# A change to a kernel

A Trainium2 kernel in Tile for eight cores. Each change is traced through the code before it is run; then its result is given, and at the end why.

## The inputs

From the reference program:

~~~python
kernel_name = 'mk_seq_preln_d1_jaxref_r4_123956'
~~~

The reference program's inputs, by name, type and shape, before any split over the cores:

~~~text
L0_attn_hidden_states: bfloat16 [2, 2048, 256]
L0_attn_Wq: bfloat16 [256, 256]
L0_attn_bq: bfloat16 [256]
L0_attn_Wqa: bfloat16 [256, 16]
L0_attn_bqa: bfloat16 [16]
L0_attn_Wk: bfloat16 [256, 256]
L0_attn_bk: bfloat16 [256]
L0_attn_Wka: bfloat16 [256, 16]
L0_attn_bka: bfloat16 [16]
L0_attn_Wt: bfloat16 [256, 256]
L0_attn_bt: bfloat16 [256]
L0_ffn_norm_weight: bfloat16 [256]
L0_ffn_router_w: bfloat16 [8, 256]
L0_ffn_sw1: bfloat16 [256, 1024]
L0_ffn_sb1: bfloat16 [1024]
L0_ffn_sw2: bfloat16 [1024, 256]
L0_ffn_sb2: bfloat16 [256]
L0_ffn_ew1: bfloat16 [8, 256, 1024]
L0_ffn_eb1: bfloat16 [8, 1024]
L0_ffn_ew2: bfloat16 [8, 1024, 256]
L0_ffn_eb2: bfloat16 [8, 256]
~~~

## The kernel

This version passes the check below.

~~~python
from contextlib import ExitStack
from concourse import mybir
from concourse.replica_groups import get_cc_xor_peer_info
import concourse.bass as bass
bf = mybir.dt.bfloat16
f32 = mybir.dt.float32
i16 = mybir.dt.int16
i32 = mybir.dt.int32
u32 = mybir.dt.uint32
ALU = mybir.AluOpType
ACT = mybir.ActivationFunctionType
AX = mybir.AxisListType
ENG = mybir.EngineType
def input_shard_spec():
    return {"L0_attn_hidden_states": ("core_a", ("core_b", "hbm"), None)}
def kernel(tc, ins, outs):
    nc = tc.nc
    out = outs[0]
    G = [list(range(8))]
    V, S, P, T = nc.vector, nc.scalar, nc.gpsimd, nc.tensor
    pid = V.partition_id()
    b4 = V.snap((pid // 4) * 4, min_val=0, max_val=4)
    b4s = S.snap((S.partition_id() // 4) * 4, min_val=0, max_val=4)
    x_in = ins["L0_attn_hidden_states"]
    def after(late, early):
        tc.add_manual_dep(late.ins, early.ins.name,
                          mybir.DependencyInfo(mybir.DependencyClass.Sync, mybir.DependencyReason.DATA), reason="pace")
    with ExitStack() as es:
        cp = es.enter_context(tc.sbuf_pool(name="const", bufs=1))
        wp = es.enter_context(tc.sbuf_pool(name="wts", bufs=1))
        sp = es.enter_context(tc.sbuf_pool(name="work", bufs=1))
        pacc = es.enter_context(tc.psum_pool(name="pacc", bufs=1))
        pmm = es.enter_context(tc.psum_pool(name="pmm", bufs=1))
        psm = es.enter_context(tc.psum_pool(name="psm", bufs=1))
        es.enter_context(tc.manual_schedule(engines={ENG.PE, ENG.SP, ENG.DVE, ENG.Activation, ENG.Pool}))
        turn = {"mm": 0, "sm": 0, "g": 0, "xga": 0}
        def ring(pool, shape, dt, name, n):
            turn[name] += 1
            return pool.tile(shape, dt, name=name, tag=f"{name}{turn[name] % n}")
        def mm(shape, dt=f32):
            return ring(pmm, shape, dt, "mm", 4)
        def sm(shape, dt=f32):
            return ring(psm, shape, dt, "sm", 2)
        def wt(name, shape):
            return wp.tile(shape, bf, name=name)
        bj = cp.tile([128, 10], f32, name="bj")
        V.memset(bj[:], 0.0)
        V.tensor_copy(bj[:, 8:9], bj[:, bass.ds(b4, 1)])
        kd = "(k p) n -> p k n"
        xb = sp.tile([128, 4, 256], bf, name="xb")
        xsrc = x_in[0].rearrange("(p a) d -> p a d", a=4)
        Wq, Wk, Wt_ = wt("Wq", [128, 2, 256]), wt("Wk", [128, 2, 256]), wt("Wt", [128, 2, 256])
        Wqa, Wka = wt("Wqa", [128, 2, 16]), wt("Wka", [128, 2, 16])
        nc.sync.dma_start(out=xb[:, 0:2], in_=xsrc[:, 0:2])
        nc.scalar.dma_start(out=Wq[:], in_=ins["L0_attn_Wq"][:, :].rearrange(kd, p=128))
        nc.sync.dma_start(out=xb[:, 2:4], in_=xsrc[:, 2:4])
        nc.scalar.dma_start(out=Wqa[:], in_=ins["L0_attn_Wqa"][:, :].rearrange(kd, p=128))
        nc.sync.dma_start(out=Wk[:], in_=ins["L0_attn_Wk"][:, :].rearrange(kd, p=128))
        vecs = wt("vecs", [128, 4, 2])
        nc.sync.dma_start(out=Wka[:], in_=ins["L0_attn_Wka"][:, :].rearrange(kd, p=128))
        for i, n in enumerate(("L0_attn_bq", "L0_attn_bk", "L0_ffn_norm_weight", "L0_attn_bt")):
            nc.sync.dma_start(out=vecs[:, i], in_=ins[n][:].rearrange("(k p) -> p k", p=128))
        nc.sync.dma_start(out=Wt_[:], in_=ins["L0_attn_Wt"][:, :].rearrange(kd, p=128))
        rw, rows = wt("rw", [8, 256]), wt("rows", [128, 2, 256])
        P.memset(rows[:], 0.0)
        nc.sync.dma_start(out=rw[:], in_=ins["L0_ffn_router_w"][:, :])
        for i, n in enumerate(("L0_attn_bq", "L0_attn_bt")):
            nc.sync.dma_start(out=rows[i:i + 1, 0], in_=ins[n][:].unsqueeze(0))
        nc.sync.dma_start(out=rows[0:1, 1], in_=ins["L0_ffn_sb2"][:].unsqueeze(0))
        sb1, eb1, eb2 = wt("sb1", [128, 8]), wt("eb1", [128, 8, 8]), wt("eb2", [8, 256])
        sw1, sw2 = wt("sw1", [128, 2, 1024]), wt("sw2", [128, 8, 256])
        w2r = "(p m) n -> p m n"
        early = wp.tile([128, 4, 2048], bf, name="ew_early", tag="ew_early")
        ew1 = [early[:, 2 * e].rearrange("p (k n) -> p k n", k=2) for e in range(2)]
        ew2 = [early[:, 2 * e + 1].rearrange("p (m n) -> p m n", m=8) for e in range(2)]
        ew1 += [wt(f"ew1_{e}", [128, 2, 1024])[:] for e in range(2, 8)]
        ew2 += [wt(f"ew2_{e}", [128, 8, 256])[:] for e in range(2, 8)]
        def load_big(t, src, gate):
            after(nc.sync.dma_start(out=t, in_=src), gate)
        def load_expert(e, which, gate):
            if which == 1:
                load_big(ew1[e], ins["L0_ffn_ew1"][e].rearrange(kd, p=128), gate)
            else:
                load_big(ew2[e], ins["L0_ffn_ew2"][e].rearrange(w2r, m=8), gate)
        onesb = cp.tile([128, 128], bf, name="onesb")
        P.memset(onesb[:], 1.0)
        identb = cp.tile([128, 128], bf, name="identb")
        P.affine_select(out=identb[:], in_=onesb[:], compare_op=ALU.is_equal, fill=0.0, base=0,
                        pattern=[[-1, 128]], channel_multiplier=1)
        cneg = cp.tile([128, 256], bf, name="cneg")
        P.memset(cneg[:], -1.0 / 256.0)
        Cm = cp.tile([128, 2, 256], bf, name="Cm")
        P.affine_select(out=Cm[:], in_=cneg[:].unsqueeze(1).to_broadcast([128, 2, 256]), compare_op=ALU.not_equal,
                        fill=255.0 / 256.0, base=0, pattern=[[128, 2], [-1, 256]], channel_multiplier=1)
        expo = cp.tile([128, 4], f32, name="expo")
        P.memset(expo[:], -0.5)
        mone = cp.tile([128, 4], f32, name="mone")
        P.memset(mone[:], -1.0)
        onesf = cp.tile([128, 128], f32, name="onesf")
        P.memset(onesf[:], 1.0)
        warm = cp.tile([128, 1], f32, name="warm")
        S.activation(warm[:], onesb[:, 0:1], ACT.Exp)
        S.copy(bj[:, 9:10], bj[:, bass.ds(b4s, 1)])
        st = sp.tile([128, 4, 6], f32, name="st")
        mv = sp.tile([128, 4, 2], f32, name="mv")
        rs1 = sp.tile([128, 4], f32, name="rs1")
        xT = sp.tile([128, 2, 512], bf, name="xT")
        def tr_w(W):
            pt = mm([128, 2, 256], bf)
            for ki in range(2):
                for ko in range(2):
                    T.transpose(pt[:, ko, ki * 128:(ki + 1) * 128], W[:, ki, ko * 128:(ko + 1) * 128], identb[:])
            return pt
        def center(W, transposed):
            pt = mm([128, 2, 256])
            for j in range(2):
                for k in range(2):
                    if transposed:
                        T.matmul(pt[:, j], lhsT=W[:, k, j * 128:(j + 1) * 128], rhs=Cm[:, k], start=(k == 0), stop=(k == 1))
                    else:
                        T.matmul(pt[:, j], lhsT=Cm[:, k, j * 128:(j + 1) * 128], rhs=W[:, k], start=(k == 0), stop=(k == 1))
            return pt
        def wtile(name):
            return wp.tile([128, 2, 256], bf, name=name)
        def proj(Wc, a, pt):
            for k in range(2):
                T.matmul(pt[:], lhsT=xT[:, k, a * 128:(a + 1) * 128], rhs=Wc[:, k], start=(k == 0), stop=(k == 1))
        def stats(a):
            V.bn_stats(out=st[:, a], in_=xb[:, a])
            V.bn_aggr(out=mv[:, a], in_=st[:, a])
        def xT_half(h):
            pt = mm([128, 2, 256], bf)
            for a in range(2):
                for k in range(2):
                    T.transpose(pt[:, k, a * 128:(a + 1) * 128], xb[:, 2 * h + a, k * 128:(k + 1) * 128], identb[:])
            return pt
        def warm_pe(n):
            pt = mm([128, 128])
            for _ in range(n):
                T.matmul(pt[:], lhsT=onesb[:], rhs=onesb[:], start=True, stop=True)
        warm_pe(17)
        p0 = xT_half(0)
        S.copy(xT[:, :, 0:256], p0[:])
        pWqT = center(Wq, True)
        WqTc = wtile("WqTc")
        S.copy(WqTc[:], pWqT[:])
        p1 = xT_half(1)
        ve1 = sp.tile([128, 4], f32, name="ve1")
        def bn(a):
            V.bn_stats(out=st[:, a], in_=xb[:, a])
        def ag(a):
            V.bn_aggr(out=mv[:, a], in_=st[:, a])
        bn(0)
        bn(1)
        ag(0)
        bn(2)
        ag(1)
        bn(3)
        ag(2)
        ag(3)
        V.tensor_scalar(out=ve1[:], in0=mv[:, :, 1], scalar1=1e-5, scalar2=None, op0=ALU.add)
        P.tensor_tensor(out=rs1[:], in0=ve1[:], in1=expo[:], op=ALU.pow)
        V.tensor_copy(xT[:, :, 256:512], p1[:])
        hm0 = cp.tile([128, 2, 16], f32, name="hm0")
        hm = cp.tile([128, 2, 16], f32, name="hm")
        P.affine_select(out=hm0[:], in_=onesf[:, :32].rearrange("p (k h) -> p k h", k=2), compare_op=ALU.is_ge, fill=0.0, base=0,
                        pattern=[[128, 2], [-16, 16]], channel_multiplier=1)
        P.affine_select(out=hm[:], in_=hm0[:], compare_op=ALU.is_ge, fill=0.0, base=15,
                        pattern=[[-128, 2], [16, 16]], channel_multiplier=-1)
        warm_pe(3)
        pf = sm([128, 2, 16])
        for ki in range(2):
            for ko in range(2):
                T.matmul(pf[:, ki], lhsT=WqTc[:, ko, ki * 128:(ki + 1) * 128], rhs=Wqa[:, ko], start=(ko == 0), stop=(ko == 1))
        Wqq = sp.tile([128, 2, 16], bf, name="Wqq")
        V.tensor_scalar(out=Wqq[:], in0=pf[:], scalar1=0.25, scalar2=None, op0=ALU.mult)
        pWqc = center(Wq, False)
        Wqc = wtile("Wqc")
        S.copy(Wqc[:], pWqc[:])
        triu = cp.tile([128, 128], bf, name="triu")
        P.affine_select(out=triu[:], in_=onesb[:], compare_op=ALU.is_gt, fill=0.0, base=0,
                        pattern=[[1, 128]], channel_multiplier=-1)
        iot = cp.tile([128, 256], i16, name="iot")
        P.iota(iot[:], pattern=[[1, 256]], base=0, channel_multiplier=0)
        reset = cp.tile([128, 4, 8], f32, name="reset")
        P.memset(reset[:], 1.0)
        P.memset(reset[:, :, 0:1], 0.0)
        xt = [sp.tile([128, 2, 512], bf, name=f"xt{a}") for a in range(4)]
        for a in range(4):
            P.memset(xt[a][:, :, 256:512], 0.0)
        io8 = cp.tile([128, 8, 8], f32, name="io8")
        P.iota(io8[:], pattern=[[0, 8], [1, 8]], base=0, channel_multiplier=0, allow_small_or_imprecise_dtypes=True)
        def score_mm(LT, W):
            ps = sm([128, 4, 16])
            for a in range(4):
                for k in range(2):
                    T.matmul(ps[:, a], lhsT=LT[:, k, a * 128:(a + 1) * 128], rhs=W[:, k], start=(k == 0), stop=(k == 1))
            return ps
        def b4h(ap):
            return ap.unsqueeze(1).to_broadcast([128, 4, 16])
        def soft_max(ps, tag, fill1, fill2, fill3):
            sc = sp.tile([128, 4, 16], f32, name="sc" + tag)
            V.tensor_tensor(out=sc[:], in0=ps[:], in1=rs1[:].unsqueeze(2).to_broadcast([128, 4, 16]), op=ALU.mult)
            m16 = sp.tile([128, 16], bf, name="m16" + tag)
            V.tensor_reduce(out=m16[:], in_=sc[:].rearrange("p a h -> p h a"), axis=AX.X, op=ALU.max)
            pT = sm([16, 128], bf)
            T.transpose(pT[:], m16[:], identb[:])
            fill1()
            nm = sp.tile([16, 1], bf, name="nm" + tag)
            V.tensor_reduce(out=nm[:], in_=pT[:], axis=AX.X, op=ALU.max, negate=True)
            pa = sm([128, 2, 3, 16])
            T.matmul(pa[:, :, 2], lhsT=nm[:].to_broadcast([16, 128]), rhs=identb[:16, :16].unsqueeze(1).to_broadcast([16, 2, 16]), start=True, stop=True)
            fill2()
            d = sp.tile([128, 4, 16], f32, name="d" + tag)
            V.tensor_tensor(out=d[:], in0=sc[:], in1=b4h(pa[:, 0, 2]), op=ALU.add)
            E = sp.tile([128, 4, 16], bf, name="E" + tag)
            S.activation(E[:], d[:], ACT.Exp)
            fill3()
            return E, pa
        def pool_send(E, pa, tok, tag):
            for j in range(2):
                for a in range(4):
                    T.matmul(pa[:, j, 0], lhsT=tok[:, a, j * 128:(j + 1) * 128], rhs=E[:, a], start=(a == 0), stop=(a == 3))
            for a in range(4):
                T.matmul(pa[:, :, 1], lhsT=onesb[:], rhs=E[:, a].unsqueeze(1).to_broadcast([128, 2, 16]), start=(a == 0), stop=(a == 3))
            t = sp.tile([128, 2, 3, 16], f32, name="t" + tag)
            V.tensor_tensor(out=t[:], in0=pa[:], in1=hm[:].unsqueeze(2).to_broadcast([128, 2, 3, 16]), op=ALU.mult)
            pay = sp.tile([128, 6], f32, name="pay" + tag)
            V.tensor_reduce(out=pay[:], in_=t[:].rearrange("p k j h -> p (k j) h"), axis=AX.X, op=ALU.add)
            al = sp.tile([128, 8, 6], f32, name="al" + tag)
            with tc.collective(replica_groups=G, shared_outs=[al[:]], sems=1) as cc:
                (recv,) = cc.sems
                inc = cc.remote_dma_broadcast_einops(al[:], pay[:], remote_sem=recv, repeat="R p f -> S p R f")
                cc.wait_inc(recv, inc, acquire=[al[:]])
            return al
        def combine(al, tag, scale=None):
            my = al[:, bass.ds(b4, 4), :].rearrange("p r (k j) -> p r k j", k=2)
            my_s = al[:, bass.ds(b4s, 4), :].rearrange("p r (k j) -> p r k j", k=2)
            M = sp.tile([128, 2], f32, name="M" + tag)
            first = V.tensor_reduce(out=M[:], in_=my[:, :, :, 2].rearrange("p r k -> p k r"), axis=AX.X, op=ALU.min)
            F2 = sp.tile([128, 4, 2], f32, name="F2" + tag)
            for k in range(2):
                S.activation(F2[:, :, k], my_s[:, :, k, 2], ACT.Exp, scale=-1.0, bias=M[:, k:k + 1])
            W = sp.tile([128, 4, 2, 2], f32, name="W" + tag)
            V.tensor_tensor(out=W[:], in0=my[:, :, :, 0:2], in1=F2[:].unsqueeze(3).to_broadcast([128, 4, 2, 2]), op=ALU.mult)
            R = sp.tile([128, 2, 2], f32, name="R" + tag)
            V.tensor_reduce(out=R[:], in_=W[:].rearrange("p r k j -> p k j r"), axis=AX.X, op=ALU.add)
            pr = sp.tile([128, 2], f32, name="pr" + tag)
            ri = sp.tile([128, 2], f32, name="ri" + tag)
            V.reciprocal(ri[:], R[:, :, 1])
            num = R[:, :, 0]
            if scale is not None:
                u = sp.tile([128, 2], f32, name="u" + tag)
                V.tensor_tensor(out=u[:], in0=num, in1=scale[:], op=ALU.mult)
                num = u[:]
            pr = sp.tile([128, 2], f32, name="pr" + tag)
            V.tensor_tensor(out=pr[:], in0=num, in1=ri[:], op=ALU.mult)
            return pr, first
        Qt = sp.tile([128, 4, 256], bf, name="Qt")
        Kt = sp.tile([128, 4, 256], bf, name="Kt")
        Wkc = wtile("Wkc")
        def evac_tok(eng, dst, a, pt):
            if eng is S:
                S.activation(dst[:, a], pt[:], ACT.Copy, scale=rs1[:, a:a + 1])
            else:
                V.tensor_scalar(out=dst[:, a], in0=pt[:], scalar1=rs1[:, a:a + 1], scalar2=None, op0=ALU.mult)
        ps = score_mm(xT, Wqq)
        pWkc = center(Wk, False)
        S.copy(Wkc[:], pWkc[:])
        def tok_tile(Wc, dst, a, eng):
            pt = mm([128, 256])
            proj(Wc, a, pt)
            return lambda: evac_tok(eng, dst, a, pt)
        late = []
        def fq1():
            tok_tile(Wqc, Qt, 0, S)()
            tok_tile(Wqc, Qt, 1, S)()
        def fq2():
            late.append(tok_tile(Wqc, Qt, 2, V))
            late.append(tok_tile(Wqc, Qt, 3, S))
        def fq3():
            for f in late:
                f()
        Eq, paq = soft_max(ps, "q", fq1, fq2, fq3)
        alq = pool_send(Eq, paq, Qt, "q")
        vecf = cp.tile([128, 4, 2], f32, name="vecf")
        V.tensor_copy(vecf[:], vecs[:])
        bqb = sp.tile([128, 2, 128], bf, name="bqb")
        btb = sp.tile([128, 2, 128], bf, name="btb")
        for k in range(2):
            P.tensor_scalar(out=bqb[:, k], in0=onesb[:], scalar1=vecf[:, 0, k:k + 1], scalar2=None, op0=ALU.mult)
            P.tensor_scalar(out=btb[:, k], in0=onesb[:], scalar1=vecf[:, 3, k:k + 1], scalar2=None, op0=ALU.mult)
        Wka25 = sp.tile([128, 2, 16], f32, name="Wka25")
        V.tensor_scalar(out=Wka25[:], in0=Wka[:], scalar1=0.25, scalar2=None, op0=ALU.mult)
        Wkab = sp.tile([128, 2, 16], f32, name="Wkab")
        V.tensor_tensor(out=Wkab[:], in0=Wka25[:], in1=vecf[:, 0].unsqueeze(2).to_broadcast([128, 2, 16]), op=ALU.mult)
        kT = sp.tile([128, 2, 512], bf, name="kT")
        for j in range(2):
            pt = mm([128, 512])
            for k in range(2):
                T.matmul(pt[:], lhsT=Wkc[:, k, j * 128:(j + 1) * 128], rhs=xT[:, k], start=(k == 0), stop=(k == 1))
            S.copy(kT[:, j], pt[:])
        pr1, g1 = combine(alq, "q")
        after(nc.sync.dma_start(out=sb1[:], in_=ins["L0_ffn_sb1"][:].rearrange("(p m) -> p m", m=8)), g1)
        after(nc.sync.dma_start(out=eb2[:], in_=ins["L0_ffn_eb2"][:, :]), g1)
        load_big(sw1[:], ins["L0_ffn_sw1"][:, :].rearrange(kd, p=128), g1)
        load_big(sw2[:], ins["L0_ffn_sw2"][:, :].rearrange(w2r, m=8), g1)
        Wa = sp.tile([128, 2, 16], bf, name="Wa")
        for k in range(2):
            V.scalar_tensor_tensor(out=Wa[:, k], in0=Wka25[:, k], scalar=pr1[:, k:k + 1], in1=Wkab[:, k], op0=ALU.mult, op1=ALU.add)
        for a in range(4):
            tok_tile(Wkc, Kt, a, S)()
        qT = sp.tile([128, 2, 512], bf, name="qT")
        def q_transposed(k):
            pt = mm([128, 512], bf)
            for a in range(4):
                T.transpose(pt[:, a * 128:(a + 1) * 128], Qt[:, a, k * 128:(k + 1) * 128], identb[:])
            S.activation(qT[:, k], pt[:], ACT.Identity, bias=vecf[:, 0, k:k + 1])
        q_transposed(0)
        warm_pe(6)
        ps = score_mm(kT, Wa)
        pq = sp.tile([128, 2], f32, name="pq")
        V.tensor_tensor(out=pq[:], in0=pr1[:], in1=vecf[:, 0], op=ALU.add)
        bkq = sp.tile([128, 2], f32, name="bkq")
        x1p = [pacc.tile([128, 2, 256], f32, name=f"x1p{h}") for h in range(2)]
        def x1(a):
            return x1p[a % 2][:, a // 2]
        def acc_mm(a, lhsT, rhs, start=False, stop=False):
            T.matmul(x1(a), lhsT=lhsT, rhs=rhs, start=start, stop=stop, skip_group_check=True)
        q_transposed(1)
        warm_pe(4)
        def fk1():
            for a in (0, 1):
                acc_mm(a, identb[:], xb[:, a], start=(a < 2))
            warm_pe(2)
        def fk2():
            for a in (2, 3):
                acc_mm(a, identb[:], xb[:, a], start=(a < 2))
            acc_mm(0, identb[:], Qt[:, 0])
        def fk3():
            V.tensor_tensor(out=bkq[:], in0=pq[:], in1=vecf[:, 1], op=ALU.mult)
        Ek, pak = soft_max(ps, "k", fk1, fk2, fk3)
        alk = pool_send(Ek, pak, Kt, "k")
        sb1f = cp.tile([128, 8], f32, name="sb1f")
        P.tensor_copy(sb1f[:], sb1[:])
        eoS = []
        for i in range(2):
            t = sp.tile([128, 2, 512], bf, name=f"eoS{i}")
            P.memset(t[:], 0.0)
            eoS.append(t)
        WqT, WtT = wtile("WqT"), wtile("WtT")
        p = tr_w(Wt_)
        S.copy(WtT[:], p[:])
        prw = sm([128, 2, 8], bf)
        for k in range(2):
            T.transpose(prw[:, k], rw[:, k * 128:(k + 1) * 128], identb[:8, :8])
        Rf = sp.tile([128, 2, 8], f32, name="Rf")
        V.tensor_tensor(out=Rf[:], in0=prw[:], in1=vecf[:, 2].unsqueeze(2).to_broadcast([128, 2, 8]), op=ALU.mult)
        def split(dst, src):
            V.tensor_copy(dst[:, :, 0:8], src)
            V.tensor_tensor(out=dst[:, :, 8:16], in0=src, in1=dst[:, :, 0:8], op=ALU.subtract)
        RH = sp.tile([128, 2, 16], bf, name="RH")
        split(RH, Rf[:])
        for a in range(4):
            if a:
                acc_mm(a, identb[:], Qt[:, a])
            acc_mm(a, onesb[:], rows[:, 0])
        p = tr_w(Wq)
        def hl_mm(dst, l0, l1, W):
            for i, (k, o) in enumerate(((0, 0), (1, 0), (0, 8), (1, 8))):
                T.matmul(dst, lhsT=(l0, l1)[k], rhs=W[:, k, o:o + 8], start=(i == 0), stop=(i == 3))
        pwr = sm([128, 2, 8])
        for j in range(2):
            hl_mm(pwr[:, j], WtT[:, 0, j * 128:(j + 1) * 128], WtT[:, 1, j * 128:(j + 1) * 128], RH)
        def s48(name):
            return sp.tile([128, 4, 8], f32, name=name)
        def s4(name):
            return sp.tile([128, 4], f32, name=name)
        def bc(ap):
            return ap.unsqueeze(2).to_broadcast([128, 4, 8])
        def be(ap):
            return ap.unsqueeze(1).to_broadcast([128, 4, 8])
        pb = sm([128, 6, 8])
        for a in range(4):
            sl = slice(a * 128, (a + 1) * 128)
            hl_mm(pb[:, a], xT[:, 0, sl], xT[:, 1, sl], RH)
        hl_mm(pb[:, 4], onesb[:], onesb[:], RH)
        hl_mm(pb[:, 5], btb[:, 0], btb[:, 1], RH)
        warm_pe(10)
        pr2, g2 = combine(alk, "k", pq)
        S.copy(WqT[:], p[:])
        load_expert(0, 1, g2)
        after(nc.sync.dma_start(out=eb1[:], in_=ins["L0_ffn_eb1"][:, :].rearrange("e (p m) -> p e m", m=8)), g2)
        load_expert(0, 2, g2)
        for e in range(1, 8):
            load_expert(e, 1, g2)
            load_expert(e, 2, g2)
        WtR = sp.tile([128, 2, 8], f32, name="WtR")
        S.copy(WtR[:], pwr[:])
        pk = sp.tile([128, 2], f32, name="pk")
        V.tensor_tensor(out=pk[:], in0=pr2[:], in1=bkq[:], op=ALU.add)
        Wts = sp.tile([128, 2, 256], bf, name="Wts")
        for k in range(2):
            V.tensor_scalar(out=Wts[:, k], in0=Wt_[:, k], scalar1=pk[:, k:k + 1], scalar2=None, op0=ALU.mult)
        RHm = sp.tile([128, 2, 8], f32, name="RHm")
        for k in range(2):
            V.scalar_tensor_tensor(out=RHm[:, k], in0=WtR[:, k], scalar=pk[:, k:k + 1], in1=Rf[:, k], op0=ALU.mult, op1=ALU.add)
        RM = sp.tile([128, 2, 16], bf, name="RM")
        for a in (0, 2, 1, 3):
            for k in range(2):
                acc_mm(a, qT[:, k, a * 128:(a + 1) * 128], Wts[:, k], stop=(k == 1))
        warm_pe(11)
        st2 = sp.tile([128, 4, 6], f32, name="st2")
        mv2 = [sp.tile([128, 2, 2], f32, name=f"mv2{h}") for h in range(2)]
        ve2 = [sp.tile([128, 2], f32, name=f"ve2{h}") for h in range(2)]
        fr2 = [sp.tile([128, 2], f32, name=f"fr2{h}") for h in range(2)]
        nb2 = [sp.tile([128, 1], f32, name=f"nb2{h}") for h in range(2)]
        fr, mean = s4("fr"), s4("mean")
        hh = [sp.tile([128, 256], bf, name=f"hh{a}") for a in range(4)]
        nT = [sp.tile([128, 512], bf, name=f"nT{k}") for k in range(2)]
        def bn2(a):
            V.bn_stats(out=st2[:, a], in_=x1(a))
        def ag2(a):
            V.bn_aggr(out=mv2[a // 2][:, a % 2], in_=st2[:, a])
        def var_done(h):
            V.tensor_scalar(out=ve2[h][:], in0=mv2[h][:, :, 1], scalar1=1.0 + 1e-8, scalar2=1e-13, op0=ALU.mult, op1=ALU.add)
            P.tensor_tensor(out=fr2[h][:], in0=ve2[h][:], in1=expo[:, 0:2], op=ALU.pow)
        def hh_pair(h):
            V.scalar_tensor_tensor(out=nb2[h][:], in0=mv2[h][:, 1, 0:1], scalar=-1.0, in1=fr2[h][:, 1:2], op0=ALU.mult, op1=ALU.mult)
            S.activation(hh[2 * h + 1][:], x1(2 * h + 1), ACT.Identity, scale=fr2[h][:, 1:2], bias=nb2[h][:])
            V.tensor_scalar(out=hh[2 * h][:], in0=x1(2 * h), scalar1=mv2[h][:, 0, 0:1], scalar2=fr2[h][:, 0:1],
                            op0=ALU.subtract, op1=ALU.mult)
        def nT_half(h):
            pts = []
            for k in range(2):
                pt = mm([128, 256], bf)
                for a in range(2):
                    T.transpose(pt[:, a * 128:(a + 1) * 128], hh[2 * h + a][:, k * 128:(k + 1) * 128], identb[:])
                pts.append(pt)
            V.tensor_scalar(out=nT[0][:, h * 256:(h + 1) * 256], in0=pts[0][:], scalar1=vecf[:, 2, 0:1], scalar2=None, op0=ALU.mult)
            S.activation(nT[1][:, h * 256:(h + 1) * 256], pts[1][:], ACT.Copy, scale=vecf[:, 2, 1:2])
        bn2(0)
        bn2(2)
        ag2(0)
        bn2(1)
        V.tensor_copy(RM[:, :, 0:8], RHm[:])
        ag2(1)
        bn2(3)
        var_done(0)
        V.tensor_tensor(out=RM[:, :, 8:16], in0=RHm[:], in1=RM[:, :, 0:8], op=ALU.subtract)
        ag2(2)
        ag2(3)
        var_done(1)
        pg_ = sm([128, 3, 8])
        for j in range(2):
            hl_mm(pg_[:, j], WqT[:, 0, j * 128:(j + 1) * 128], WqT[:, 1, j * 128:(j + 1) * 128], RM)
        hl_mm(pg_[:, 2], bqb[:, 0], bqb[:, 1], RM)
        warm_pe(6)
        GM = sp.tile([128, 2, 16], bf, name="GM")
        csb = sp.tile([128, 2, 8], f32, name="csb")
        base, lm2 = s48("base"), s48("lm2")
        hh_pair(0)
        V.tensor_copy(GM[:, :, 0:8], pg_[:, 0:2])
        V.tensor_copy(csb[:], pb[:, 4:6])
        hh_pair(1)
        A_, B_ = s4("A_"), s4("B_")
        for h in range(2):
            P.tensor_copy(fr[:, 2 * h:2 * h + 2], fr2[h][:])
            P.tensor_copy(mean[:, 2 * h:2 * h + 2], mv2[h][:, :, 0])
        P.tensor_tensor(out=A_[:], in0=fr[:], in1=rs1[:], op=ALU.mult)
        P.tensor_tensor(out=B_[:], in0=A_[:], in1=mv[:, :, 0], op=ALU.mult)
        nT_half(0)
        V.tensor_tensor(out=GM[:, :, 8:16], in0=pg_[:, 0:2], in1=GM[:, :, 0:8], op=ALU.subtract)
        V.tensor_tensor(out=base[:], in0=pb[:, 0:4], in1=be(csb[:, 1]), op=ALU.add)
        nT_half(1)
        V.tensor_tensor(out=base[:], in0=base[:], in1=be(pg_[:, 2]), op=ALU.add)
        V.tensor_tensor(out=lm2[:], in0=be(csb[:, 0]), in1=bc(mean[:]), op=ALU.mult)
        pl = sm([128, 5, 8])
        hl_mm(pl[:, 4], onesb[:], onesb[:], GM)
        for a in range(4):
            sl = slice(a * 128, (a + 1) * 128)
            hl_mm(pl[:, a], xT[:, 0, sl], xT[:, 1, sl], GM)
        for a in range(4):
            acc_mm(a, onesb[:], rows[:, 1])
        lg, lgm, t1 = s48("lg"), s48("lgm"), s48("t1")
        V.tensor_tensor(out=lm2[:], in0=base[:], in1=lm2[:], op=ALU.subtract)
        V.tensor_tensor(out=t1[:], in0=pl[:, 0:4], in1=bc(A_[:]), op=ALU.mult)
        V.tensor_tensor(out=lm2[:], in0=lm2[:], in1=bc(fr[:]), op=ALU.mult)
        V.tensor_tensor(out=lgm[:], in0=be(pl[:, 4]), in1=bc(B_[:]), op=ALU.mult)
        V.tensor_tensor(out=t1[:], in0=t1[:], in1=lm2[:], op=ALU.add)
        V.tensor_tensor(out=lg[:], in0=t1[:], in1=lgm[:], op=ALU.subtract)
        gsh = sp.tile([128, 8, 512], bf, name="gsh")
        def shared1(m, eng):
            ph = mm([128, 512])
            for k in range(2):
                T.matmul(ph[:], lhsT=sw1[:, k, m::8], rhs=nT[k][:], start=(k == 0), stop=(k == 1))
            if eng is S:
                S.activation(gsh[:, m], ph[:], ACT.Relu, bias=sb1f[:, m:m + 1])
            else:
                V.tensor_scalar(out=gsh[:, m], in0=ph[:], scalar1=sb1f[:, m:m + 1], scalar2=0.0, op0=ALU.add, op1=ALU.max)
        def shared2(a):
            for m in range(8):
                acc_mm(a, gsh[:, m, a * 128:(a + 1) * 128], sw2[:, m])
        def shared_half(lo, hi):
            for m in range(lo, hi):
                acc_mm(3, gsh[:, m, 384:512], sw2[:, m])
        ex, pr = s48("ex"), s48("pr")
        S.activation(ex[:], lg[:], ACT.Exp, scale=-1.0)
        shared1(0, S)
        shared1(1, S)
        shared1(2, S)
        shared1(3, S)
        V.tensor_scalar(out=ex[:], in0=ex[:], scalar1=1.0, scalar2=None, op0=ALU.add)
        V.reciprocal(pr[:], ex[:])
        mx8 = s48("mx8")
        ix8 = sp.tile([128, 4, 8], u32, name="ix8")
        for a in range(4):
            V.max(out=mx8[:, a], in_=pr[:, a])
        for a in range(4):
            V.max_index(out=ix8[:, a], in_max=mx8[:, a], in_values=pr[:, a])
        oh = sp.tile([128, 4, 2, 8], f32, name="oh")
        V.tensor_tensor(out=oh[:], in0=io8[:].rearrange("p (a t) e -> p a t e", a=4),
                        in1=ix8[:, :, 0:2].unsqueeze(3).to_broadcast([128, 4, 2, 8]), op=ALU.is_equal)
        mask = sp.tile([128, 4, 8], bf, name="mask")
        V.tensor_tensor(out=mask[:], in0=oh[:, :, 0], in1=oh[:, :, 1], op=ALU.add)
        for m in range(4, 8):
            shared1(m, S)
        pe2 = sm([128, 2, 8], bf)
        for k in range(2):
            T.transpose(pe2[:, k], eb2[:, k * 128:(k + 1) * 128], identb[:8, :8])
        eb2T = sp.tile([128, 2, 8], f32, name="eb2T")
        prk = sm([128, 13, 8])
        T.matmul(prk[:, 0:4], lhsT=triu[:], rhs=mask[:], start=True, stop=True)
        T.matmul(prk[:, 4:8], lhsT=onesb[:], rhs=mask[:], start=True, stop=True)
        for j in range(4):
            T.matmul(prk[:, 9 + j:13], lhsT=onesb[:], rhs=mask[:, 0:4 - j], start=(j == 0), stop=(j == 3), skip_group_check=True)
        for a in range(2):
            shared2(a)
        ci = sp.tile([1, 8], i32, name="ci")
        oi = sp.tile([1, 8, 8], i32, name="oi")
        cnt, inc_, off, rank = s48("cnt"), s48("inc_"), s48("off"), s48("rank")
        gp = [s48(f"gp{i}") for i in range(2)]
        pos = [s4(f"pos{i}") for i in range(2)]
        V.tensor_copy(cnt[:], prk[:, 4:8])
        V.tensor_copy(oi[:, :, 2:8:2], prk[0:1, 9:12].rearrange("p a e -> p e a"))
        V.tensor_tensor_scan(out=inc_[:].rearrange("p a e -> p (a e)"), data0=reset[:].rearrange("p a e -> p (a e)"),
                             data1=cnt[:].rearrange("p a e -> p (a e)"), initial=0.0, op0=ALU.mult, op1=ALU.add)
        V.tensor_scalar(out=ci[:], in0=prk[0:1, 12], scalar1=1.0, scalar2=512.0, op0=ALU.max, op1=ALU.min)
        V.tensor_tensor(out=off[:], in0=inc_[:], in1=cnt[:], op=ALU.subtract)
        V.tensor_copy(oi[:, :, 1:7:2], off[0:1, 1:4].rearrange("p a e -> p e a"))
        V.tensor_tensor(out=rank[:], in0=prk[:, 0:4], in1=off[:], op=ALU.add)
        V.tensor_copy(oi[:, :, 0:1], off[0:1, 0:1].rearrange("p a e -> p e a"))
        for i in range(2):
            V.tensor_tensor(out=gp[i][:], in0=rank[:], in1=oh[:, :, i], op=ALU.mult)
        for i in range(2):
            V.tensor_reduce(out=pos[i][:], in_=gp[i][:], axis=AX.X, op=ALU.add)
        why = "counts are clamped to 1..512; offsets are prefix sums of a tile's 256 picks or an expert's 512"
        def loads(ap, engines, top):
            return nc.values_load_multi_w_load_instructions(ap, engines=engines, min_val=0, max_val=top,
                                                            skip_runtime_bounds_check_because=why)[1]
        sh = {}
        def shapes(nm, eng, n_e):
            sh[nm] = [eng.shape_register(e) for e in range(8)]
            for q in range(2):
                eng.move_shape(sh[nm][4 * q:4 * q + 4], [[(1, n_e[e])] for e in range(4 * q, 4 * q + 4)])
        def dyn(nm, e, ap):
            return ap.shape_from_register(sh[nm][e])
        n_e = loads(ci[0:1, :], [ENG.PE, ENG.Activation], 512)
        shapes("T", T, n_e)
        shapes("S", S, n_e)
        offs = {"V": {}, "P": {}}
        def offsets(nm, e):
            n = 5 if nm == "V" and e < 7 else 7
            offs[nm][e] = loads(oi[0:1, e, 0:n], [ENG.DVE if nm == "V" else ENG.Pool], 384)
        for e in range(2):
            offsets("P", e)
        pick = [[sp.tile([128, 256], bf, name=f"pick{a}{i}") for i in range(2)] for a in range(4)]
        for a in range(4):
            for i in range(2):
                V.tensor_scalar(out=pick[a][i][:], in0=iot[:], scalar1=pos[i][:, a:a + 1], scalar2=None, op0=ALU.is_equal)
        xga, gs, po = {}, {}, {}
        def seg_in(nm, e, a):
            return slice(0, 128) if a == 0 else bass.ds(offs[nm][e][2 * a], 128)
        def seg_tile(nm, e, a):
            return bass.ds(offs[nm][e][max(2 * a - 1, 0)], 128)
        def copy_in(nm, e, a):
            if a == 0:
                xga[e] = ring(sp, [128, 2, 512], bf, "xga", 3)
            (V if nm == "V" else P).tensor_copy(xga[e][:, :, seg_in(nm, e, a)], xt[a][:, :, seg_tile(nm, e, a)])
        for a in range(4):
            for k in range(2):
                pg = mm([128, 256])
                for i in range(2):
                    T.matmul(pg[:], lhsT=hh[a][:, k * 128:(k + 1) * 128], rhs=pick[a][i][:], start=(i == 0), stop=(i == 1))
                if k == 0 or a == 0:
                    S.activation(xt[a][:, k, 0:256], pg[:], ACT.Copy, scale=vecf[:, 2, k:k + 1])
                else:
                    V.tensor_scalar(out=xt[a][:, k, 0:256], in0=pg[:], scalar1=vecf[:, 2, k:k + 1], scalar2=None, op0=ALU.mult)
            copy_in("P", 0, a)
        shared2(2)
        eb1f = cp.tile([128, 8, 8], f32, name="eb1f")
        V.tensor_copy(eb1f[:], eb1[:])
        shapes("V", V, loads(ci[0:1, :], [ENG.DVE], 512))
        V.tensor_copy(eb2T[:], pe2[:])
        for a in range(4):
            copy_in("P", 1, a)
        den = s4("den")
        wgt = []
        Sm = [sp.tile([128, 2, 128], bf, name=f"Sm{a}") for a in range(4)]
        wsl = sp.tile([128, 4, 2], f32, name="wsl")
        def pick_weights():
            P.tensor_tensor(out=den[:], in0=mx8[:, :, 0], in1=mx8[:, :, 1], op=ALU.add)
            P.tensor_scalar(out=den[:], in0=den[:], scalar1=1e-6, scalar2=None, op0=ALU.add)
            P.tensor_tensor(out=den[:], in0=den[:], in1=mone[:], op=ALU.pow)
            for i in range(2):
                w_ = sp.tile([128, 4], bf, name=f"w{i}")
                P.tensor_tensor(out=w_[:], in0=mx8[:, :, i], in1=den[:], op=ALU.mult)
                wgt.append(w_)
        def slot_weights():
            pt = mm([128, 4, 2])
            for a in range(4):
                for j in range(2):
                    for i in range(2):
                        T.matmul(pt[:, a, j:j + 1], lhsT=pick[a][i][:, j * 128:(j + 1) * 128], rhs=wgt[i][:, a:a + 1], start=(i == 0), stop=(i == 1))
            V.tensor_copy(wsl[:], pt[:])
        def sm_block(a):
            pt = mm([128, 2, 128])
            for j in range(2):
                for i in range(2):
                    T.matmul(pt[:, j], lhsT=pick[a][i][:, j * 128:(j + 1) * 128], rhs=identb[:], start=(i == 0), stop=(i == 1))
            for j in range(2):
                S.activation(Sm[a][:, j], pt[:, j], ACT.Copy, scale=wsl[:, a, j:j + 1])
        eoT = [sp.tile([128, 2, 512], bf, name=f"eoT{a}") for a in range(4)]
        def copy_out(nm, e, a):
            (V if nm == "V" else P).tensor_copy(eoT[a][:, :, seg_tile(nm, e, a)], eoS[e % 2][:, :, seg_in(nm, e, a)])
        def up(e, m):
            if m == 0:
                gs[e] = ring(sp, [128, 8, 512], bf, "g", 2)
            ph = mm([128, 512])
            for k in range(2):
                T.matmul(dyn("T", e, ph[:]), lhsT=ew1[e][:, k, m::8], rhs=dyn("T", e, xga[e][:, k]), start=(k == 0), stop=(k == 1))
            if m % 2 == 0:
                S.activation(dyn("S", e, gs[e][:, m]), dyn("S", e, ph[:]), ACT.Relu, bias=eb1f[:, e, m:m + 1])
            else:
                V.tensor_scalar(out=dyn("V", e, gs[e][:, m]), in0=dyn("V", e, ph[:]), scalar1=eb1f[:, e, m:m + 1], scalar2=0.0, op0=ALU.add, op1=ALU.max)
        def down(e, m):
            if m == 0:
                po[e] = [sm([128, 512]) for k in range(2)]
            for k in range(2):
                T.matmul(dyn("T", e, po[e][k][:]), lhsT=ew2[e][:, m, k * 128:(k + 1) * 128], rhs=dyn("T", e, gs[e][:, m]), start=(m == 0), stop=(m == 7))
        def down_out(e):
            S.activation(dyn("S", e, eoS[e % 2][:, 0]), dyn("S", e, po[e][0][:]), ACT.Identity, bias=eb2T[:, 0, e:e + 1])
            V.tensor_scalar(out=dyn("V", e, eoS[e % 2][:, 1]), in0=dyn("V", e, po[e][1][:]), scalar1=eb2T[:, 1, e:e + 1], scalar2=None, op0=ALU.add)
        offsets("V", 2)
        for e in range(8):
            todo = iter(range(8))
            for m in range(8):
                up(e, m)
                if e == 0 and 2 <= m < 6:
                    shared_half(m - 2, m - 1)
                if e:
                    for _ in range((0, 0, 0, 2, 1, 1, 2, 2)[m]):
                        down(e - 1, next(todo))
                if m == 0 and e + 2 < 8:
                    offsets("P", e + 2)
                if m == 4 and 2 <= e <= 5:
                    sm_block(e - 2)
                if m % 2 and e + 2 < 8:
                    copy_in("VVVP"[m // 2], e + 2, m // 2)
                if m == 5 and e + 3 < 8:
                    offsets("V", e + 3)
            if e == 0:
                pick_weights()
            else:
                down_out(e - 1)
                for a in range(4):
                    copy_out("P", e - 1, a)
                if e == 1:
                    slot_weights()
        shared_half(4, 7)
        for m in range(8):
            down(7, m)
        down_out(7)
        for a in range(3):
            copy_out("V", 7, a)
        copy_out("P", 7, 3)
        shared_half(7, 8)
        of = out[:].flatten_outer_dims().rearrange("(r p a) d -> p r a d", r=8, p=128)
        order = (0, 1, 2, 3)
        obs, eo, pts = {}, {}, {}
        def back(a):
            pts[a] = [mm([128, 256], bf) for j in range(2)]
            eo[a] = sp.tile([128, 2, 256], bf, name=f"eo{a}")
            for j in range(2):
                for k in range(2):
                    T.transpose(pts[a][j][:, k * 128:(k + 1) * 128], eoT[a][:, k, j * 128:(j + 1) * 128], identb[:])
            V.tensor_copy(eo[a][:, 0], pts[a][0][:])
            S.copy(eo[a][:, 1], pts[a][1][:])
        def final(a):
            for j in range(2):
                acc_mm(a, Sm[a][:, j], eo[a][:, j], stop=(j == 1))
            obs[a] = sp.tile([128, 256], bf, name=f"ob{a}")
            (V.tensor_copy if a % 2 == 0 else S.copy)(obs[a][:], x1(a))
        back(0)
        back(1)
        for a in order:
            final(a)
            if a < 2:
                back(a + 2)
        ev = wp.tile([128, 4, 7, 256], bf, name="ev", tag="ew_early")
        with tc.collective(replica_groups=G, shared_outs=[ev[:]], sems=4) as cc:
            for arm in tc.SwitchCoreId([ENG.Pool, ENG.SP]):
                r = arm.logical % 8
                node, first = arm.node_id_4, arm.logical % 128 - r
                if r == 0:
                    n = sum(get_cc_xor_peer_info(first + q, q, node_id_4=node).peer_dma_mask.bit_count() for q in range(1, 8))
                    cc.wait_entry_barrier(synchronizes=[ev[:]])
                    for a in order:
                        nc.sync.dma_start(out=of[:, 0, a], in_=obs[a][:])
                    for a in order:
                        cc.wait_inc(cc.sems[a], n, acquire=[ev[:, a]])
                        nc.sync.dma_start(out=of[:, 1:8, a], in_=ev[:, a])
                else:
                    to = get_cc_xor_peer_info(first + r, r, node_id_4=node)
                    for a in order:
                        cc.remote_dma(ev[:, a, r - 1], obs[a][:], remote_sem=cc.sems[a], pid=to.peer_pid,
                                      routing_id=to.peer_routing_id, dma_engine_mask=to.peer_dma_mask)
~~~

## The check

Each version is built for the chip and then run in the instruction-level simulator with its race detector on. The run must end, and the outputs must be finite and agree with the reference within bounds. A version can fail by a data race, a semaphore race, a deadlock, NaN or inf, wrong values, a read of memory that it has not written, or a refusal by the build. The simulator fills memory that was never written with NaN and refuses most reads of bytes that still belong to an earlier tile. Tile gives a tile its slot at its first write; tiles of one tag take their slots in the order in which the code first writes them, while other ready work may be reordered; a deadlock over slots is found when the kernel is built. The race detector takes semaphore waits and drains, with what follows from them, as order. Queue order serves between TensorE's matmuls and transposes, except in the row-tile case below; on another engine it does not order a compute instruction's write after an earlier compute instruction's read, whatever the distance. It also counts as data races, when nothing orders them, two engines on one PSUM bank and 32-partition quadrant, reads included; two matmuls from different row tiles of one tiling mode into one bank and quadrant; and two Pool instructions in which different Q7 cores both read or both write the same 16 partitions, the cores being counted from each operand's start partition. A wait on an engine's compute instruction covers its earlier compute instructions. Most reads of SBUF or PSUM bytes last written under another tensor's name are refused, padding included.

## Change 1, to the kernel above

~~~diff
--- before.py
+++ after.py
@@ -61,15 +61,14 @@
         for i, n in enumerate(("L0_attn_bq", "L0_attn_bk", "L0_ffn_norm_weight", "L0_attn_bt")):
             nc.sync.dma_start(out=vecs[:, i], in_=ins[n][:].rearrange("(k p) -> p k", p=128))
         nc.sync.dma_start(out=Wt_[:], in_=ins["L0_attn_Wt"][:, :].rearrange(kd, p=128))
-        rw, rows = wt("rw", [8, 256]), wt("rows", [128, 2, 256])
+        rw, rows = wt("rw", [8, 256]), wt("rows", [128, 256])
         P.memset(rows[:], 0.0)
         nc.sync.dma_start(out=rw[:], in_=ins["L0_ffn_router_w"][:, :])
         for i, n in enumerate(("L0_attn_bq", "L0_attn_bt")):
-            nc.sync.dma_start(out=rows[i:i + 1, 0], in_=ins[n][:].unsqueeze(0))
-        nc.sync.dma_start(out=rows[0:1, 1], in_=ins["L0_ffn_sb2"][:].unsqueeze(0))
-        sb1, eb1, eb2 = wt("sb1", [128, 8]), wt("eb1", [128, 8, 8]), wt("eb2", [8, 256])
+            nc.sync.dma_start(out=rows[i:i + 1, :], in_=ins[n][:].unsqueeze(0))
+        sb1, eb1, eb2, sb2 = wt("sb1", [8, 128]), wt("eb1", [64, 128]), wt("eb2", [8, 256]), wt("sb2", [128, 256])
         sw1, sw2 = wt("sw1", [128, 2, 1024]), wt("sw2", [128, 8, 256])
-        w2r = "(p m) n -> p m n"
+        w2r = "(m p) n -> p m n"
         early = wp.tile([128, 4, 2048], bf, name="ew_early", tag="ew_early")
         ew1 = [early[:, 2 * e].rearrange("p (k n) -> p k n", k=2) for e in range(2)]
         ew2 = [early[:, 2 * e + 1].rearrange("p (m n) -> p m n", m=8) for e in range(2)]
@@ -301,7 +300,7 @@
                 T.matmul(pt[:], lhsT=Wkc[:, k, j * 128:(j + 1) * 128], rhs=xT[:, k], start=(k == 0), stop=(k == 1))
             S.copy(kT[:, j], pt[:])
         pr1, g1 = combine(alq, "q")
-        after(nc.sync.dma_start(out=sb1[:], in_=ins["L0_ffn_sb1"][:].rearrange("(p m) -> p m", m=8)), g1)
+        after(nc.sync.dma_start(out=sb1[:], in_=ins["L0_ffn_sb1"][:].rearrange("(m p) -> m p", m=8)), g1)
         after(nc.sync.dma_start(out=eb2[:], in_=ins["L0_ffn_eb2"][:, :]), g1)
         load_big(sw1[:], ins["L0_ffn_sw1"][:, :].rearrange(kd, p=128), g1)
         load_big(sw2[:], ins["L0_ffn_sw2"][:, :].rearrange(w2r, m=8), g1)
@@ -342,7 +341,6 @@
         Ek, pak = soft_max(ps, "k", fk1, fk2, fk3)
         alk = pool_send(Ek, pak, Kt, "k")
         sb1f = cp.tile([128, 8], f32, name="sb1f")
-        P.tensor_copy(sb1f[:], sb1[:])
         eoS = []
         for i in range(2):
             t = sp.tile([128, 2, 512], bf, name=f"eoS{i}")
@@ -351,20 +349,22 @@
         WqT, WtT = wtile("WqT"), wtile("WtT")
         p = tr_w(Wt_)
         S.copy(WtT[:], p[:])
-        prw = sm([128, 2, 8], bf)
+        prw = sm([128, 3, 8], bf)
         for k in range(2):
             T.transpose(prw[:, k], rw[:, k * 128:(k + 1) * 128], identb[:8, :8])
+        T.transpose(prw[:, 2], sb1[:], identb[:8, :8])
         Rf = sp.tile([128, 2, 8], f32, name="Rf")
-        V.tensor_tensor(out=Rf[:], in0=prw[:], in1=vecf[:, 2].unsqueeze(2).to_broadcast([128, 2, 8]), op=ALU.mult)
+        V.tensor_tensor(out=Rf[:], in0=prw[:, 0:2], in1=vecf[:, 2].unsqueeze(2).to_broadcast([128, 2, 8]), op=ALU.mult)
         def split(dst, src):
             V.tensor_copy(dst[:, :, 0:8], src)
             V.tensor_tensor(out=dst[:, :, 8:16], in0=src, in1=dst[:, :, 0:8], op=ALU.subtract)
         RH = sp.tile([128, 2, 16], bf, name="RH")
         split(RH, Rf[:])
+        S.copy(sb1f[:], prw[:, 2])
         for a in range(4):
             if a:
                 acc_mm(a, identb[:], Qt[:, a])
-            acc_mm(a, onesb[:], rows[:, 0])
+            acc_mm(a, onesb[:], rows[:])
         p = tr_w(Wq)
         def hl_mm(dst, l0, l1, W):
             for i, (k, o) in enumerate(((0, 0), (1, 0), (0, 8), (1, 8))):
@@ -390,7 +390,8 @@
         pr2, g2 = combine(alk, "k", pq)
         S.copy(WqT[:], p[:])
         load_expert(0, 1, g2)
-        after(nc.sync.dma_start(out=eb1[:], in_=ins["L0_ffn_eb1"][:, :].rearrange("e (p m) -> p e m", m=8)), g2)
+        after(nc.sync.dma_start(out=eb1[:], in_=ins["L0_ffn_eb1"][:, :].rearrange("e (m p) -> (e m) p", m=8)), g2)
+        after(nc.sync.dma_start(out=sb2[:], in_=ins["L0_ffn_sb2"][:].unsqueeze(0).to_broadcast([128, 256])), g2)
         load_expert(0, 2, g2)
         for e in range(1, 8):
             load_expert(e, 1, g2)
@@ -445,9 +446,9 @@
         bn2(1)
         V.tensor_copy(RM[:, :, 0:8], RHm[:])
         ag2(1)
+        V.tensor_tensor(out=RM[:, :, 8:16], in0=RHm[:], in1=RM[:, :, 0:8], op=ALU.subtract)
+        var_done(0)
         bn2(3)
-        var_done(0)
-        V.tensor_tensor(out=RM[:, :, 8:16], in0=RHm[:], in1=RM[:, :, 0:8], op=ALU.subtract)
         ag2(2)
         ag2(3)
         var_done(1)
@@ -480,8 +481,6 @@
         for a in range(4):
             sl = slice(a * 128, (a + 1) * 128)
             hl_mm(pl[:, a], xT[:, 0, sl], xT[:, 1, sl], GM)
-        for a in range(4):
-            acc_mm(a, onesb[:], rows[:, 1])
         lg, lgm, t1 = s48("lg"), s48("lgm"), s48("t1")
         V.tensor_tensor(out=lm2[:], in0=base[:], in1=lm2[:], op=ALU.subtract)
         V.tensor_tensor(out=t1[:], in0=pl[:, 0:4], in1=bc(A_[:]), op=ALU.mult)
@@ -493,17 +492,16 @@
         def shared1(m, eng):
             ph = mm([128, 512])
             for k in range(2):
-                T.matmul(ph[:], lhsT=sw1[:, k, m::8], rhs=nT[k][:], start=(k == 0), stop=(k == 1))
+                T.matmul(ph[:], lhsT=sw1[:, k, m * 128:(m + 1) * 128], rhs=nT[k][:], start=(k == 0), stop=(k == 1))
             if eng is S:
                 S.activation(gsh[:, m], ph[:], ACT.Relu, bias=sb1f[:, m:m + 1])
             else:
                 V.tensor_scalar(out=gsh[:, m], in0=ph[:], scalar1=sb1f[:, m:m + 1], scalar2=0.0, op0=ALU.add, op1=ALU.max)
         def shared2(a):
             for m in range(8):
-                acc_mm(a, gsh[:, m, a * 128:(a + 1) * 128], sw2[:, m])
-        def shared_half(lo, hi):
-            for m in range(lo, hi):
-                acc_mm(3, gsh[:, m, 384:512], sw2[:, m])
+                shared_mm(a, m)
+        def shared_mm(a, m):
+            acc_mm(a, gsh[:, m, a * 128:(a + 1) * 128], sw2[:, m])
         ex, pr = s48("ex"), s48("pr")
         S.activation(ex[:], lg[:], ACT.Exp, scale=-1.0)
         shared1(0, S)
@@ -523,19 +521,21 @@
                         in1=ix8[:, :, 0:2].unsqueeze(3).to_broadcast([128, 4, 2, 8]), op=ALU.is_equal)
         mask = sp.tile([128, 4, 8], bf, name="mask")
         V.tensor_tensor(out=mask[:], in0=oh[:, :, 0], in1=oh[:, :, 1], op=ALU.add)
-        for m in range(4, 8):
+        for m in range(4, 6):
             shared1(m, S)
-        pe2 = sm([128, 2, 8], bf)
-        for k in range(2):
-            T.transpose(pe2[:, k], eb2[:, k * 128:(k + 1) * 128], identb[:8, :8])
         eb2T = sp.tile([128, 2, 8], f32, name="eb2T")
         prk = sm([128, 13, 8])
         T.matmul(prk[:, 0:4], lhsT=triu[:], rhs=mask[:], start=True, stop=True)
         T.matmul(prk[:, 4:8], lhsT=onesb[:], rhs=mask[:], start=True, stop=True)
         for j in range(4):
             T.matmul(prk[:, 9 + j:13], lhsT=onesb[:], rhs=mask[:, 0:4 - j], start=(j == 0), stop=(j == 3), skip_group_check=True)
-        for a in range(2):
-            shared2(a)
+        for m in range(6, 8):
+            shared1(m, S)
+        pe2 = sm([128, 10, 8], bf)
+        for k in range(2):
+            T.transpose(pe2[:, k], eb2[:, k * 128:(k + 1) * 128], identb[:8, :8])
+        T.transpose(pe2[:, 2:10], eb1[:], identb[:64, :64])
+        shared2(0)
         ci = sp.tile([1, 8], i32, name="ci")
         oi = sp.tile([1, 8, 8], i32, name="oi")
         cnt, inc_, off, rank = s48("cnt"), s48("inc_"), s48("off"), s48("rank")
@@ -568,10 +568,11 @@
         n_e = loads(ci[0:1, :], [ENG.PE, ENG.Activation], 512)
         shapes("T", T, n_e)
         shapes("S", S, n_e)
-        offs = {"V": {}, "P": {}}
+        offs = {"V": {}, "P": {}, "S": {}}
+        eng_of = {"V": ENG.DVE, "P": ENG.Pool, "S": ENG.Activation}
         def offsets(nm, e):
             n = 5 if nm == "V" and e < 7 else 7
-            offs[nm][e] = loads(oi[0:1, e, 0:n], [ENG.DVE if nm == "V" else ENG.Pool], 384)
+            offs[nm][e] = loads(oi[0:1, e, 0:n], [eng_of[nm]], 384)
         for e in range(2):
             offsets("P", e)
         pick = [[sp.tile([128, 256], bf, name=f"pick{a}{i}") for i in range(2)] for a in range(4)]
@@ -597,11 +598,11 @@
                 else:
                     V.tensor_scalar(out=xt[a][:, k, 0:256], in0=pg[:], scalar1=vecf[:, 2, k:k + 1], scalar2=None, op0=ALU.mult)
             copy_in("P", 0, a)
-        shared2(2)
+        shared2(1)
         eb1f = cp.tile([128, 8, 8], f32, name="eb1f")
-        V.tensor_copy(eb1f[:], eb1[:])
+        V.tensor_copy(eb1f[:], pe2[:, 2:10])
         shapes("V", V, loads(ci[0:1, :], [ENG.DVE], 512))
-        V.tensor_copy(eb2T[:], pe2[:])
+        V.tensor_copy(eb2T[:], pe2[:, 0:2])
         for a in range(4):
             copy_in("P", 1, a)
         den = s4("den")
@@ -638,13 +639,13 @@
                 gs[e] = ring(sp, [128, 8, 512], bf, "g", 2)
             ph = mm([128, 512])
             for k in range(2):
-                T.matmul(dyn("T", e, ph[:]), lhsT=ew1[e][:, k, m::8], rhs=dyn("T", e, xga[e][:, k]), start=(k == 0), stop=(k == 1))
+                T.matmul(dyn("T", e, ph[:]), lhsT=ew1[e][:, k, m * 128:(m + 1) * 128], rhs=dyn("T", e, xga[e][:, k]), start=(k == 0), stop=(k == 1))
             if m % 2 == 0:
                 S.activation(dyn("S", e, gs[e][:, m]), dyn("S", e, ph[:]), ACT.Relu, bias=eb1f[:, e, m:m + 1])
             else:
                 V.tensor_scalar(out=dyn("V", e, gs[e][:, m]), in0=dyn("V", e, ph[:]), scalar1=eb1f[:, e, m:m + 1], scalar2=0.0, op0=ALU.add, op1=ALU.max)
         def down(e, m):
-            if m == 0:
+            if m == 0 and e < 7:
                 po[e] = [sm([128, 512]) for k in range(2)]
             for k in range(2):
                 T.matmul(dyn("T", e, po[e][k][:]), lhsT=ew2[e][:, m, k * 128:(k + 1) * 128], rhs=dyn("T", e, gs[e][:, m]), start=(m == 0), stop=(m == 7))
@@ -655,9 +656,14 @@
         for e in range(8):
             todo = iter(range(8))
             for m in range(8):
+                if e == 7 and m == 6:
+                    po[7] = [mm([128, 512]) for k in range(2)]
+                    for k in range(2):
+                        V.memset(po[7][k][:], 0.0)
                 up(e, m)
-                if e == 0 and 2 <= m < 6:
-                    shared_half(m - 2, m - 1)
+                if e == 0 and m:
+                    for q in range(m - 1, 8 if m == 7 else m):
+                        shared_mm(2, q)
                 if e:
                     for _ in range((0, 0, 0, 2, 1, 1, 2, 2)[m]):
                         down(e - 1, next(todo))
@@ -669,6 +675,8 @@
                     copy_in("VVVP"[m // 2], e + 2, m // 2)
                 if m == 5 and e + 3 < 8:
                     offsets("V", e + 3)
+                if m == 5 and e == 6:
+                    offsets("S", 7)
             if e == 0:
                 pick_weights()
             else:
@@ -677,19 +685,20 @@
                     copy_out("P", e - 1, a)
                 if e == 1:
                     slot_weights()
-        shared_half(4, 7)
+        for m in range(3):
+            shared_mm(3, m)
         for m in range(8):
             down(7, m)
-        down_out(7)
-        for a in range(3):
-            copy_out("V", 7, a)
-        copy_out("P", 7, 3)
-        shared_half(7, 8)
+        for m in range(3, 8):
+            shared_mm(3, m)
         of = out[:].flatten_outer_dims().rearrange("(r p a) d -> p r a d", r=8, p=128)
         order = (0, 1, 2, 3)
         obs, eo, pts = {}, {}, {}
+        def last_out(a):
+            S.activation(eoT[a][:, 0, seg_tile("S", 7, a)], po[7][0][:, seg_in("S", 7, a)], ACT.Identity, bias=eb2T[:, 0, 7:8])
+            V.tensor_scalar(out=eoT[a][:, 1, seg_tile("V", 7, a)], in0=po[7][1][:, seg_in("V", 7, a)], scalar1=eb2T[:, 1, 7:8], scalar2=None, op0=ALU.add)
         def back(a):
-            pts[a] = [mm([128, 256], bf) for j in range(2)]
+            pts[a] = [(sm if a in (0, 3) else mm)([128, 256], bf) for j in range(2)]
             eo[a] = sp.tile([128, 2, 256], bf, name=f"eo{a}")
             for j in range(2):
                 for k in range(2):
@@ -700,8 +709,13 @@
             for j in range(2):
                 acc_mm(a, Sm[a][:, j], eo[a][:, j], stop=(j == 1))
             obs[a] = sp.tile([128, 256], bf, name=f"ob{a}")
-            (V.tensor_copy if a % 2 == 0 else S.copy)(obs[a][:], x1(a))
+            V.tensor_tensor(out=obs[a][:], in0=x1(a), in1=sb2[:], op=ALU.add)
+        turn["mm"] += 2
+        last_out(0)
+        last_out(1)
         back(0)
+        last_out(2)
+        last_out(3)
         back(1)
         for a in order:
             final(a)
~~~

### Trace

1. Diff in order:
 - `rows` loses its second plane. New tile `sb2` [128,256]. `sb1` becomes [8,128] and `eb1` [64,128]. `w2r` becomes "(m p) n -> p m n".
 - The `sb1` DMA source becomes "(m p) -> m p". The Pool copy into `sb1f` is removed.
 - `prw` grows to [128,3,8] with a third transpose, and `S.copy` fills `sb1f`. The row matmul uses `rows[:]`.
 - The `eb1` source becomes "e (m p) -> (e m) p". `sb2` is loaded by a broadcast DMA behind `g2`.
 - The second half of `RM` and `var_done(0)` move ahead of `bn2(3)`.
 - The `rows[:, 1]` matmuls are removed. `sw1` and `ew1` slices become `m * 128:(m + 1) * 128`. `shared_mm` replaces `shared_half`.
 - `prk` comes before `pe2`. `pe2` becomes [128,10,8] with an `eb1` transpose. `shared1(6)` and `shared1(7)` and the `shared2` calls move.
 - Activation gets offsets for expert 7.
 - `po[7]` moves from tags sm to tags mm, zeroed by Vector. `down_out(7)` and its copies become `last_out`.
 - `back` takes sm for tiles 0 and 3. `turn["mm"]` skips 2. `final` adds `sb2` on Vector.

2. Hidden-index layout. Before, hidden unit p*8+m sat on partition p of block m; now it is m*128+p. `sw1[:, k, m * 128:(m + 1) * 128]` gives those units, `w2r` puts row m*128+p at [p,m], and `sb1` transposed gives `sb1f[p,m]` = sb1[m*128+p]. `eb1` row e*8+m, column p, transposed, gives column e*8+m of `pe2[:, 2:10]`, that is [p,e,m]. Use: `eb1f[:, e, m:m + 1]`. First, middle and last blocks (m = 0, 4, 7) agree for both the shared expert and the routed ones.

3. Are the new transposes legal? `sb1[:]` is [8,128] with `identb[:8, :8]`, output 8 bf16 columns, the same form as `rw`. `eb1[:]` is [64,128] with `identb[:64, :64]`, output 64 bf16 columns seen as 8 by 8. The PSUM page says a 2-byte transpose writes pairs; offset 2*8 elements is byte 32 and the run is even and contiguous, so each element lands in place. The output is three-dimensional while the input is two-dimensional; element counts match (64). Whether the builder compares dimensions exactly is not in the printed lines. A residual risk, not a finding.

4. `prw` is read by Vector (`prw[:, 0:2]`) and by Scalar (`prw[:, 2]`) in one bank. Two readers at once would be a conflict. Both accesses go through one tile in one bank, and Tile orders two engines on one bank of a tensor. Closed. The `sb1` DMA waits on `g1`, which is earlier than the k broadcast, so TensorE waiting for it makes no cycle.

5. sm ring. Successive tiles: `pb` slot i, `pg_` i+1, `pl` i, `prk` i+1, `pe2` i. `prk` needs `pg_` read out (last reader: the `base` addition), and `pe2` needs `pl` read out (`lgm`, before the softmax arithmetic). All these precede `mask` on Vector. Then `po[0]` takes both slots at expert 1; `eb1f` and `eb2T` read `pe2` on Vector before expert 0's loop. No cycle.

6. Shared accumulation. Tile 0: `shared2(0)`, tile 1: `shared2(1)`. Tile 2 in expert 0: m=1 gives q=0, m=4 gives q=3, m=7 gives q=6 and 7. Eight in all. Tile 3: `range(3)` then `range(3, 8)`. Each block appears once. Bias `sb2` is added once per tile in `final`, all 128 partitions loaded by the broadcast DMA; a DMA source may repeat. `rows` is memset whole, with bq and bt in rows 0 and 1, so the ones-matmul still sums both.

7. `RM` move: both operands, `RHm` and `RM[:, :, 0:8]`, are written earlier on Vector. `var_done(0)` still follows `ag2(0)` and `ag2(1)`. Closed.

8. mm ring in expert 7. Name the slots of `up(7,2)` to `up(7,5)` A, B, C, D; no `sm_block` runs at e=7. `po[7]` takes A, B; `up(7,6)` takes C, `up(7,7)` D. The memsets wait for evacuation of `up(7,2)` by Scalar and `up(7,3)` by Vector, both earlier in those queues. The next turn would return A; `turn["mm"] += 2` moves to C. `back(1)` takes C, D, already evacuated. `back(2)` takes A, B after `last_out(3)`, which is written before it. `back(0)` and `back(3)` take the two sm slots: `po[6]` is read by `down_out(6)`, and `back(0)` is copied out before `back(3)`. Slots never wait on later code.

9. Is `po[7]` read beyond the count? The matmuls write n columns, n in 1..512; `last_out` reads 128 columns from an offset up to 384, so within 512. Columns above n hold the memset zeros: `first_mm` clears bits, not data. With start on m=0 the data are overwritten in the n columns, so neither NaN nor unwritten bytes are read. `po[7][0]` is read by Scalar and `po[7][1]` by Vector, in different banks; the reads wait on `stop` at m=7 through the tile dependency.

10. Do the offset registers cover every index? `seg_tile` uses 2a-1 and `seg_in` 2a, at most 6 for a=3. "V", e=7 is loaded at e=4 with n=7, since `e < 7` is false. "S", e=7 is loaded at e=6, m=5, n=7. Both lists suffice. Scalar's earlier count values have gone into the shape registers by then.

11. `eoT` order. `copy_out("P", 6, a)` writes 128 columns that may run into expert 7's; `last_out(a)` must come after it. It is later in the code and touches the same tile, so Tile adds the wait. Scalar writes plane 0, Vector plane 1. Expert 7's segment starts at most at 256 and ends at 384 of 512. A tile's 256 picks stay covered, as each count is at most 128.

12. `x1` banks: tiles 0 and 2 share `x1p[0]`. `final(0)` reads on Vector; TensorE's `final(2)` on that bank waits through the tile. Dropping `rows[:, 1]` removes no start flag: starts remain in `fk1`, for tiles 0 and 1. SBUF growth is a few hundred bytes.

13. Weighing: no fault follows from the lines. The riskiest new access is the read of `po[7]` at register offsets past the count, closed by `V.memset(po[7][k][:], 0.0)`; the builder's view of the `eb1` transpose shape is the remaining doubt. The forecast is a pass.

Verdict before the run: it passes the check (chance of passing: 82 in 100).

### Result

The version passed the check.

## Why change 1 passed

A near version deadlocked:

~~~text
concourse.bass_interp.DeadlockException: Deadlock detected!
Tile mm_1738 (needed by I-1741, InstMatmult from kernel.py::705) is waiting for a slot of tag 'mm3' of pool 'pmm' (bufs=1); all of that tag's slots are held by mm_1684.
If the tiles on a line above must be live at the same time, raise bufs= for their tag or give some of them another tag.
Core 0, ins I-1742, InstMatmult from kernel.py::705 deadlocked waiting for instruction I-1741, InstMatmult from kernel.py::705 to start in instruction I-1742
Core 0, ins I-1743, InstMatmult from kernel.py::705 deadlocked waiting for instruction I-1742, InstMatmult from kernel.py::705 to start in instruction I-1743
[cut]
~~~

From that version to this one:

~~~diff
--- before.py
+++ after.py
@@ -699,5 +699,5 @@
             V.tensor_scalar(out=eoT[a][:, 1, seg_tile("V", 7, a)], in0=po[7][1][:, seg_in("V", 7, a)], scalar1=eb2T[:, 1, 7:8], scalar2=None, op0=ALU.add)
         def back(a):
-            pts[a] = [mm([128, 256], bf) for j in range(2)]
+            pts[a] = [(sm if a in (0, 3) else mm)([128, 256], bf) for j in range(2)]
             eo[a] = sp.tile([128, 2, 256], bf, name=f"eo{a}")
             for j in range(2):
@@ -711,4 +711,5 @@
             obs[a] = sp.tile([128, 256], bf, name=f"ob{a}")
             V.tensor_tensor(out=obs[a][:], in0=x1(a), in1=sb2[:], op=ALU.add)
+        turn["mm"] += 2
         last_out(0)
         last_out(1)
~~~

The place most easily broken is the slot of `po[7]`, which now comes from the four mm tags. `last_out(a)` reads it for all four tiles, with `back(0)` written between `last_out(1)` and `last_out(2)`.

By the code, `turn["mm"]` is 115 and 116 for `po[7]` (mm3, mm0) and 117 and 118 for `up(7, 6)` and `up(7, 7)` (mm1, mm2).

In the near version, `back(0)` took 119 and 120: mm3 and mm0 again. The message says mm_1738 waits for mm3, held by mm_1684. Line 705 of that version is the `T.transpose` in `back`, so by the turns these are `pts[0][0]` and `po[7][0]`. That slot frees only after `last_out(3)`, whose activation is issued behind the Scalar copy `S.copy(eo[a][:, 1], pts[a][1][:])`, which needs the waiting transposes. The message prints the TensorE side; the Scalar side is read from the code.

Here `back(0)` takes both sm slots, last used by `po[6]` and already read in `down_out(6)`. `turn["mm"] += 2` gives `back(1)` 121 and 122, the evacuated mm1 and mm2. `back(2)` takes mm3 and mm0 only after `last_out(3)`. By the counter either line alone would break this cycle; not run. In the earlier passing kernel `po[7]` sat in sm tags, so `back(0)` on mm met no such holder.

The deciding rule is in the message and the code: one slot per tag, freed by the holder's last access (here its last reader), which must not stand behind the waiter.

On a chip. No chip run of this version is shown, and a pass in the simulator leaves that open.

The trace in hindsight. The forecast was right. Step 8 decided it: it placed `po[7]` on A and B, `up(7,6)` and `up(7,7)` on C and D, and showed `back(1)` on C, D and `back(2)` on A, B after `last_out(3)`. The recount gives A as mm3, the tag in the near version's message. No step's conclusion is false; only the name in step 5 is wrong, since its "softmax arithmetic" is a sigmoid (`ACT.Exp` with `scale=-1.0`, plus 1, then `V.reciprocal`). Step 3 left the builder's view of the `eb1` transpose shape open; the pass shows that the builder accepts it. Step 13 ranked the read past the count as the riskiest access, which the zeroing `V.memset` covers; the nearer risk was the slot order of step 8.

To carry over. When a tile that is read in several pieces is moved into a tag ring, count the ring's turns and check that no tile taken between those reads lands on its slot while the last reader is queued behind that tile's own users.
